# A change to a kernel

A Trainium2 kernel in raw Bass. Each change is traced through the code before it is run; then its result is given, and at the end why.

## The inputs

From the reference program:

~~~python
kernel_name = 'mk_vit_tower_d2_tok_img768_r4_accd10'
~~~

The reference program's inputs, by name, type and shape:

~~~text
x: float32 [4, 3, 224, 224]
L0_tok_conv_w: float32 [192, 3, 4, 4]
L0_tok_conv_b: float32 [192]
L0_tok_k_w: float32 [96, 192]
L0_tok_k_b: float32 [96]
L0_tok_v_w: float32 [96, 192]
L0_tok_v_b: float32 [96]
L0_tok_q_w: float32 [96, 192]
L0_tok_q_b: float32 [96]
L0_tok_proj_w: float32 [192, 96]
L0_tok_proj_b: float32 [192]
L0_attn_Wq: float32 [192, 64]
L0_attn_Wk: float32 [192, 64]
L0_attn_Wv: float32 [192, 192]
L0_attn_Wf: float32 [192, 64]
L0_attn_bf: float32 [64]
L0_attn_Wo: float32 [192, 192]
L0_attn_gamma: float32 [192]
L0_attn_beta: float32 [192]
L0_ffn_w1: float32 [192, 96]
L0_ffn_b1: float32 [96]
L0_ffn_w2: float32 [96, 8]
L0_ffn_b2: float32 [8]
L0_ffn_down_w: float32 [8, 192, 256]
L0_ffn_down_b: float32 [8, 256]
L0_ffn_up_w: float32 [8, 256, 192]
L0_ffn_gamma: float32 [192]
L0_ffn_beta: float32 [192]
L1_attn_w_qkv: float32 [576, 192]
L1_attn_w_proj: float32 [192, 192]
L1_attn_b_proj: float32 [192]
L1_ffn_w_in: float32 [1024, 192]
L1_ffn_g_in: float32 [192]
L1_ffn_w_out: float32 [192, 512]
L1_ffn_g_out: float32 [512]
~~~

## The kernel

This version passes the check below. Parts that the changes do not touch are left out, as marked.

~~~python
from contextlib import ExitStack
import concourse.bass as bass
from concourse import mybir
F32 = mybir.dt.float32
F32R = mybir.dt.float32r
BF16 = mybir.dt.bfloat16
U32 = mybir.dt.uint32
I32 = mybir.dt.int32
ACT = mybir.ActivationFunctionType
ALU = mybir.AluOpType
AX = mybir.AxisListType
B = 4
TOK = 3136
# ... lines 14 to 17 left out
NT = B * TPI
CH = 448
TPC = CH // T
CPI = TOK // CH
NC = B * CPI
# ... lines 23 to 56 left out
def mixer_phase(nc, ins, h, bns, eye, held):
    with ExitStack() as ctx:
# ... lines 59 to 124 left out
        def _(sp):
# ... lines 126 to 133 left out
            for b in range(B):
# ... lines 135 to 140 left out
                if b >= 2:
                    sp.wait_ge(pv, SLOTS * CPI * (b - 1))
                sp.dma_start(xkey[b % 2][:], ins["xkey"][b]).then_inc(key_in[b % 2], 16)
                if b >= 1:
                    sp.wait_ge(y_mm, CPI * b)
# ... lines 146 to 148 left out
        def _(pool):
# ... lines 150 to 155 left out
            def split(b):
                pool.wait_ge(x_in, 32 * (b + 1))
                if b >= 2:
                    pool.wait_ge(pv, SLOTS * CPI * (b - 1))
# ... lines 160 to 163 left out
            for g in range(NC):
# ... lines 165 to 171 left out
                if g % CPI == 3 and g // CPI + 1 < B:
                    split(g // CPI + 1)
# ... lines 174 to 199 left out
        def _(pe):
# ... lines 201 to 240 left out
            def slot_scores(g, b, j, half, passes=(0, 0, 0), run=lambda half: half):
# ... lines 242 to 246 left out
                for n, (x, y) in enumerate(((xh, yh), (xl, yh), (xh, yl))):
# ... lines 248 to 280 left out
            def chunk(g, b, nxt, after, first=False):
                todo = list(range(UNITS)) if nxt is not None else []
# ... lines 283 to 329 left out
            for b in range(B):
                chunk(b * CPI, b, (b, 1), (b, 2), first=(b == 0))
                with pe.Fori(1, CPI - 2) as c:
                    chunk(b * CPI + c, b, (b, c + 1), (b, c + 2))
                more = b + 1 < B
                chunk(b * CPI + CPI - 2, b, (b, CPI - 1), (b + 1, 0) if more else None)
                chunk(b * CPI + CPI - 1, b, (b + 1, 0) if more else None, (b + 1, 1) if more else None)
# ... lines 337 to 342 left out
        def _(dve):
# ... lines 344 to 398 left out
            def chunk(g, first=False, last=False, enter=True):
                if not last:
# ... lines 401 to 427 left out
            chunk(NC - 1, last=True)
# ... lines 429 to 438 left out
def finish_stats(nc, name, bns, mean, rstd, vtok, eps, held=(), own=None):
    with ExitStack() as ctx:
# ... lines 441 to 445 left out
        ready = sem(f"var_{name}_ready")
# ... lines 447 to 454 left out
        def _(act):
            nc.scalar.preload_act_table(ACT.Sqrt)
            act.wait_ge(ready, 1)
            nc.scalar.activation(root[:], var[:], ACT.Sqrt).then_inc(rooted, 1)
        @block.vector
        def _(dve):
# ... lines 461 to 471 left out
            nc.vector.tensor_scalar(var[:], vtok[:], eps, None, ALU.add).then_inc(ready, 1)
# ... lines 473 to 477 left out
            dve.wait_ge(ready, 1)
            dve.wait_ge(rooted, 1)
            inverse_root(nc, dve, link, rstd[:], var[:], root[:], dif[:])
def attend_route_phase(nc, ins, h, bns, mean, rstd, minus, eye, held, tile_e, tile_r, down,
# ... lines 482 to 486 left out
    with ExitStack() as ctx:
# ... lines 488 to 499 left out
        ones = sb("ones_scan", [128, CH])
        eps5 = sb("eps5", [T, TPC])
        mhalf = sb("mhalf4", [T, TPC])
# ... lines 503 to 529 left out
        before = sb("before_in3", [T, T])
# ... lines 531 to 545 left out
        top = sb("top3", [T, TPC, E])
        which = sb("which3", [T, TPC, E], U32)
# ... lines 548 to 573 left out
        names = ("w_in", "w_ready", "brow_mm", "minus_out", "xn_ready", "xtr_mm", "xn_half", "xH_out", "xL_out", "wx_in", "wx_high", "wx_low", "qk_mm", "ff_mm", "v_mm",
# ... lines 575 to 577 left out
        S = {n: sem(f"{n}_2") for n in names}
        route_names = ("w_in", "w_ready", "down_in", "high", "split", "cleared", "ranks_ready", "stat_out", "agg_out", "veps_out", "rstd_out", "off_out",
                       "half_out", "xr_ready", "rtr_mm", "rT_out", "r1_mm", "r1_out", "lg_mm", "mx_out", "lg_out",
                       "ex_out", "sel_out", "rank_mm", "pos_out", "rank_out", "idx_out", "dvec", "map_out", "filled",
                       "tail_out", "tail_in")
        R = {n: sem(f"{n}_3") for n in route_names}
# ... lines 584 to 586 left out
        def here(g):
            return 0 <= g < NC
        @block.sync
        def _(sp):
# ... lines 591 to 600 left out
            sp.wait_ge(R["w_ready"], 3 + G3)
            for n in range(E - 1):
                r0 = E * REGION + n * CH
                sp.dma_start(rows_in[r0:r0 + CH].rearrange("(p q) d -> p (q d)", p=T), zero[:]).then_inc(
                    R["filled"], 16)
            sp.wait_ge(R["map_out"], 1)
            for e in range(E):
                r0 = sp.value_load(fill[0:1, e:e + 1], min_val=0, max_val=ROWS - CH)
                sp.dma_start(rows_in[bass.ds(r0, CH)].rearrange("(p q) d -> p (q d)", p=T), zero[:]).then_inc(
                    R["filled"], 16)
            sp.wait_ge(R["filled"], 16 * (2 * E - 1))
        @block.gpsimd
        def _(pool):
            for n, (buf, value) in enumerate(((ones[:], 1.0), (eps5[:], 1e-5), (mhalf[:], -0.5),
                                              (vt[:, :, D:V1], 1.0), (qt[M:128], 0.0), (kt[M:128], 0.0),
                                              (ktok[:, :, M:128], 0.0))):
                nc.gpsimd.memset(buf, value).then_inc(S["w_ready"], 1)
                pool.wait_ge(S["w_ready"], n + 1)
            for n, (buf, value) in enumerate(((r1[KC:KC + 1], 1.0), (zero[:], 0.0),
                                              *((x[:, :, 256:ROW], 0.0) for x in xr))):
                nc.gpsimd.memset(buf, value).then_inc(R["w_ready"], 1)
                pool.wait_ge(R["w_ready"], n + 1)
            pool.wait_ge(R["w_in"], 16 * NR)
            nc.gpsimd.tensor_copy(zero[:].rearrange("p (q d) -> p q d", q=TPC)[:, :, 257], home[:, :, 2]).then_inc(
                R["w_ready"], 1)
            def factor(g):
# ... lines 627 to 629 left out
                nc.gpsimd.tensor_tensor(veps[:], agg[:, :, 1], eps5[:], ALU.add).then_inc(S["poolc"], 1)
                pool.wait_ge(S["poolc"], g + 1)
                nc.gpsimd.tensor_tensor(rst[:], veps[:], mhalf[:], ALU.pow).then_inc(S["rst_out"], 1)
            def factor_route(r):
# ... lines 634 to 636 left out
                nc.gpsimd.tensor_tensor(veps3[:], agg3[:, :, 1], eps5[:], ALU.add).then_inc(R["veps_out"], 1)
                pool.wait_ge(R["veps_out"], r + 1)
                nc.gpsimd.tensor_tensor(rstd[:, r * TPC:(r + 1) * TPC], veps3[:], mhalf[:], ALU.pow).then_inc(
                    R["rstd_out"], 1)
            def scatter(r, k):
                if k:
                    pool.wait_ge(scattered[r % G3], 16 * (2 * TPC * (r // G3) + TPC))
                else:
                    pool.wait_ge(R["tail_out"], r + 1)
# ... lines 646 to 677 left out
        def _(pe):
            pe.wait_ge(S["w_in"], 16 * 6)
            pe.wait_ge(S["w_ready"], 8)
# ... lines 681 to 683 left out
            pe.wait_ge(S["w_ready"], 9)
            for c in range(2):
                mm = pe.matmul(pqk[0:KC, 0:D], ones[0:KC, 0:KC], wo[:, c, :], start=(c == 0), stop=(c == 1))
            mm.then_inc(S["brow_mm"], 1)
            pe.wait_ge(S["w_ready"], 10)
# ... lines 689 to 697 left out
            def project(g):
# ... lines 699 to 701 left out
                for dst, cols, done in ((pff, slice(128, 256), "ff_mm"), (pqk, slice(0, 128), "qk_mm")):
                    steps_ = ((wxh[:, 0, cols], xh[:, 0, :]), (wxh[:, 0, cols], xl[:]), (wxl[:, 0, cols], xh[:, 0, :]),
                              (wxh[:, 1, cols], xh[:, 1, :]), (wxl[:, 1, cols], xh[:, 1, :]))
                    for n, (w, x) in enumerate(steps_):
                        mm = pe.matmul(dst[:, 0:CH], w, x, start=(n == 0), stop=(n == 4))
                    mm.then_inc(S[done], 1)
            def values(g):
                if g:
                    pe.wait_ge(S["hh_out"], g)
                wh, wl = wxh[:, :, 256:256 + D], wxl[:, :, 256:256 + D]
                for q in range(TPC):
                    ts = slice(q * T, (q + 1) * T)
                    steps_ = ((xh[:, 0, ts], wh[:, 0]), (xh[:, 0, ts], wl[:, 0]), (xl[:, ts], wh[:, 0]),
                              (xh[:, 1, ts], wh[:, 1]), (xh[:, 1, ts], wl[:, 1]))
                    for n, (x, w) in enumerate(steps_):
# ... lines 717 to 729 left out
            def attend(g, tiles):
                reset = g % CPI == 0
# ... lines 732 to 843 left out
        def _(act):
# ... lines 845 to 918 left out
            act.wait_ge(S["w_ready"], 10)
# ... lines 920 to 967 left out
        def _(dve):
# ... lines 969 to 971 left out
            dve.wait_ge(S["w_ready"], 7)
            for c in range(2):
                ts = nc.vector.tensor_scalar(betb[:, c, :], ones[0:KC, 0:T], bet[:, c:c + 1], None, ALU.mult)
            ts.then_inc(S["w_ready"], 1)
# ... lines 976 to 979 left out
            ts.then_inc(S["w_ready"], 1)
# ... lines 981 to 984 left out
            ts.then_inc(S["w_ready"], 1)
# ... lines 986 to 1019 left out
            def scan(g):
                dve.wait_ge(S["gate_out"], 2 * g + 2)
                nc.vector.tensor_tensor_scan(cum[:], ones[:], gates[:], 0.0 if g % CPI == 0 else tail[:],
# ... lines 1023 to 1062 left out
            links = [0]
            def link(ins):
                links[0] = links[0] + 1
                ins.then_inc(R["dvec"], 1)
                dve.wait_ge(R["dvec"], links[0])
            def softmax_head(r):
                logit = plg.rearrange("p (q e) -> p q e", q=TPC)
                dve.wait_ge(R["lg_mm"], r + 1)
                nc.vector.tensor_reduce(peak[:, :, 0], logit, AX.X, ALU.max).then_inc(R["mx_out"], 1)
                dve.wait_ge(R["mx_out"], r + 1)
                nc.vector.tensor_tensor(lg[:], logit, peak[:].broadcast_to([T, TPC, E]),
# ... lines 1074 to 1079 stand in the diff
                link(mx)
                nc.vector.tensor_tensor(both[:], top[:, :, 0:1], top[:, :, 1:2], ALU.add)
            def choose(r):
                for q in range(TPC):
                    mx = nc.vector.max_index(which[:, q, :], top[:, q, :], ex[:, q, :])
                link(mx)
                link(nc.vector.tensor_tensor(pick[:], number[:].unsqueeze(1).unsqueeze(1).broadcast_to([T, TPC, 2, E]),
                                             which[:, :, 0:2].unsqueeze(3).broadcast_to([T, TPC, 2, E]), ALU.is_equal))
                nc.vector.tensor_tensor(sel[:], pick[:, :, 0, :], pick[:, :, 1, :], ALU.add).then_inc(R["sel_out"], 1)
            def share(r):
                link(nc.vector.scalar_tensor_tensor(both[:], total[:], 1e-8, both[:], ALU.mult, ALU.add))
                if r >= 2:
                    dve.wait_ge(R["tail_in"], 2 * r - 2)
                nc.vector.tensor_scalar(ticket[r % 2][:, :, :, 1], home[:, :, 0:2], float(r * CH), None, ALU.add)
                link(nc.vector.reciprocal(both[:], both[:]))
                nc.vector.tensor_tensor(ticket[r % 2][:, :, :, 0], top[:, :, 0:2], both[:].broadcast_to([T, TPC, 2]),
                                        ALU.mult).then_inc(R["tail_out"], 1)
# ... lines 1097 to 1112 left out
            def map_tiles():
# ... lines 1114 to 1120 left out
                link(nc.vector.tensor_tensor_scan(cumul[:], ones[0:T, 0:E], need[:], 0.0, ALU.mult, ALU.add))
# ... lines 1122 to 1145 left out
            nc.vector.tensor_copy(all_rows[:], ones[0:T, 0:T]).then_inc(R["ranks_ready"], 1)
            for g in range(NC + 3):
# ... lines 1148 to 1155 left out
                if here(g - 1):
                    add_out(g - 1, 1)
                    take_stats(g - 1)
                if here(g - 3):
                    take_rank(g - 3)
                if here(g + 1):
                    low_x(g + 1)
                if here(g):
                    sums_out(g)
                if here(g - 1):
# ... lines 1166 to 1172 stand in the diff
                    gate_in(g + 1)
                    elu_in(g + 1)
                if here(g):
                    sums_stats(g, (0, 1))
                if here(g + 1):
                    scan(g + 1)
                    elu_out(g + 1)
                if g >= NC and g - NC < 2:
                    split_low(g - NC)
                if here(g - 2):
                    softmax_head(g - 2)
                if here(g + 1):
                    q_and_k(g + 1)
# ... lines 1186 to 1191 stand in the diff
        rows_in = nc.dram_tensor("rows_in", [ROWS, ROW], F32, kind="Internal").ap()
        rows_out = nc.dram_tensor("rows_out", [2 * NTOK + 2 * CH, D], F32, kind="Internal").ap()
        with ExitStack() as inner:
            sbi, _, _ = allocator(nc, inner)
            tile_e = sbi("tile_e", [1, 64], I32)
            tile_r = sbi("tile_r", [1, 64], I32)
            down = sbi("down", [128, E, 4, HID], F32R)
            route_sems = []
            attend_route_phase(nc, ins, h, bns, mean, rstd, minus, eye, route_sems, tile_e, tile_r,
                               down, rows_in, scattered, brow_in)
            tile_phase(nc, ins, eye, down, tile_e, tile_r, rows_in, rows_out, held + route_sems, returned)
        attention_and_ffn_phase(nc, ins, h, bns, mean, rstd, var, minus, eye, rows_out, out)
def tile_phase(nc, ins, eye, down, tile_e, tile_r, rows_in, rows_out, held, returned):
    with ExitStack() as ctx:
# ... lines 1206 to 1222 left out
        py = [ps(f"py3_{i}", [T, 2, 512]) for i in range(2)]
        names = ("w_in", "xtr_mm", "xT_out", "xL_out", "down_mm", "z_out", "zl_out", "up_mm", "y_out", "y2_out", "high", "split",
                 "tail_out", "other_out")
        S = {n: sem(f"{n}_3b") for n in names}
# ... lines 1227 to 1230 left out
        def tiles(eng, tile):
# ... lines 1232 to 1236 left out
            for t in range(NTILE - 4, NTILE):
                tile(t, t % 4, t // 2, last=(t == NTILE - 1), enter=(t < NTILE - 2))
# ... lines 1239 to 1241 left out
        def _(sp):
# ... lines 1243 to 1246 left out
            def load(t, i):
                src = rows(rows_in, t)
                if after(t, 2):
                    sp.wait_ge(S["w_in"], 16)
                    sp.wait_ge(S["xtr_mm"], t - 1)
                    sp.wait_ge(S["tail_out"], t - 1)
# ... lines 1253 to 1260 left out
            def tile(t, r, n, last=False, enter=True):
# ... lines 1262 to 1278 left out
        def _(pe):
# ... lines 1280 to 1289 left out
            def down_product(t, i, n):
                pe.wait_ge(wd_in[i], 16 * (n + 1))
                pe.wait_ge(S["xL_out"], t + 1)
                for m in range(2):
# ... lines 1294 to 1298 left out
                    for s_, (w, x) in enumerate(steps_):
                        mm = pe.matmul(pz[m][:, 0:CH], wd[i][:, w, cols], x, start=(s_ == 0), stop=(s_ == 4))
                    mm.then_inc(S["down_mm"], 1)
            def up(t, i):
# ... lines 1303 to 1309 left out
                for q in range(TPC):
                    cols = slice(q * T, (q + 1) * T)
                    for m in range(2):
                        for n, (zz, w) in enumerate(((zh, uph), (zl, uph), (zh, upl))):
# ... lines 1314 to 1318 left out
            def tile(t, r, n, last=False, enter=True):
                i = r % 2
                if not last:
# ... lines 1322 to 1329 left out
        def _(act):
# ... lines 1331 to 1347 left out
            def take_y(t, r, n):
                act.wait_ge(S["tail_out"], t + 1)
# ... lines 1350 to 1356 left out
            def tile(t, r, n, last=False, enter=True):
                i = r % 2
                if not last:
# ... lines 1360 to 1383 left out
        def _(dve):
# ... lines 1385 to 1389 left out
            def take_tail(t, r, n):
                dve.wait_ge(x_in[r % 2], 16 * (n + 1))
                if after(t, 4):
                    dve.wait_ge(returned[r % 2], 16 * TPC * (n - 1))
                if r % 2:
                    nc.vector.tensor_scalar(other[:], xb[1][:, :, 257], float(2 * NTOK), float(CH), ALU.is_ge,
                                            ALU.mult).then_inc(S["other_out"], 1)
                nc.vector.tensor_copy(gate[r][:], xb[r % 2][:, :, 256:257])
                if r % 2:
                    dve.wait_ge(S["other_out"], n + 1)
                    nc.vector.tensor_tensor(home[r][:], xb[1][:, :, 257], other[:], ALU.add).then_inc(S["tail_out"], 1)
                else:
                    nc.vector.tensor_copy(home[r][:], xb[0][:, :, 257]).then_inc(S["tail_out"], 1)
# ... lines 1403 to 1408 left out
                                            ALU.subtract).then_inc(S["zl_out"], 1)
            def take_y(t, r, n):
                dve.wait_ge(S["tail_out"], t + 1)
                if after(t, 2):
                    dve.wait_ge(returned[r % 2], 16 * TPC * n)
                dve.wait_ge(S["up_mm"], 2 * t + 1)
                for q in range(2):
                    ts = nc.vector.tensor_scalar(yb[r % 2][:, q, :], py[r % 2][:, 0, q * D:(q + 1) * D],
                                                 gate[r][:, q, :], None, ALU.mult)
                ts.then_inc(S["y_out"], 1)
# ... lines 1419 to 1427 stand in the diff
                dve.wait_ge(S["high"], half + 1)
                lo = upl[:, half * E:(half + 1) * E, :]
                nc.vector.tensor_tensor(lo, lo.bitcast(F32), uph[:, half * E:(half + 1) * E, :].bitcast(F32),
                                        ALU.subtract).then_inc(S["split"], 1)
            take_tail(0, 0, 0)
            take_low(0, 0)
            split_low(0)
            split_low(1)
            tiles(dve, tile)
            take_y(NTILE - 1, (NTILE - 1) % 4, (NTILE - 1) // 2)
def attention_and_ffn_phase(nc, ins, h, bns, mean, rstd, var, minus, eye, rows_out, out):
# ... lines 1439 to 1441 left out
    RB = D - 128
    LATE = CPI + 2
    RING = LATE + 1
    COLS = (slice(0, 128), slice(128, D))
    ROWS4 = (128, RB)
    with ExitStack() as ctx:
# ... lines 1448 to 1451 left out
        eps5 = sb("eps5_3", [T, TPC])
        mhalf = sb("mhalf_3", [T, TPC])
# ... lines 1454 to 1470 left out
        wl = sb("wl4", [128, 2, 2 * D], F32R)
# ... lines 1472 to 1478 left out
        xTB = sb("xTB4", [RB + 1, RING, CH])
# ... lines 1480 to 1483 left out
        sums = [sb(f"sums4_{i}", [128, 3, CPI]) for i in range(2)]
        nrm = sb("nrm4", [128, 3])
        knrm = sb("knrm4", [RB, 1])
        spare = sb("spare4", [RB, 1])
# ... lines 1488 to 1492 left out
        kvT = [sb(f"kvT4_{i}", [r, r]) for i, r in enumerate(ROWS4)]
        wimg = sb("wimg4", [128, 2, D])
# ... lines 1495 to 1497 left out
        pg = [pgram[:, 0:D], pgram[:, D:D + RB]]
# ... lines 1499 to 1507 left out
        ones = sb("ones5", [128, 128])
# ... lines 1509 to 1511 left out
        mhalf5 = sb("mhalf5", [T, NT])
# ... lines 1513 to 1544 left out
        names = ("e_in", "w_in", "w_ready", "xa_out", "stat_out", "agg_out", "veps_out",
                 "rst_out", "off_out", "nrm_out", "dvec3", "hm_out", "stat4_out", "agg4_out", "veps4_out", "rst4_out",
                 "off4_out", "xn_ready", "xtr_mm", "xH_out", "xL_out", "xT_out", "qk_mm", "b_sum", "a_sum",
                 "g_mm", "g_out", "gt_mm", "gt_out", "t2_mm", "t2_out", "kv_mm", "kv_out", "m1_mm", "m1_out",
                 "wi_mm", "wi_out", "o_mm", "h_out", "dvec", "split")
        S = {n: sem(f"{n}_4") for n in names}
        names5 = ("w_in", "gin_in", "set", "wc", "wsum_mm", "wsc_out", "ready", "xq_out", "xtr_mm", "xT_out", "in_mm", "up_mm",
                  "sg_out", "y_out", "yg_out", "ssq_out", "r2_in", "r2_out", "yq_out", "ytr_mm", "yT_out", "o_mm",
                  "o_out", "stored", "dvec", "dvec2", "xg_out", "am_out", "fac_in", "fac_out", "scaled", "d2_out",
                  "xr_out", "yr_out", "s2_out", "ya_out")
        F = {n: sem(f"{n}_5") for n in names5}
        out_t = out.rearrange("b (t p) d -> p (b t) d", p=T)
        first_in = [sem(f"first_in{i}_4") for i in range(4)]
# ... lines 1558 to 1564 stand in the diff
        def here(g):
            return 0 <= g < NC
        @block.sync
        def _(sp):
# ... lines 1569 to 1576 stand in the diff
            sp.dma_start(gout[:], ins["gout5"]).then_inc(F["gin_in"], 16)
            def store(g):
                sp.wait_ge(F["o_out"], 2 * g + 2)
                sp.dma_start(out_t[:, g * TPC:(g + 1) * TPC, :], ho).then_inc(F["stored"], 16)
            for g in range(NC):
                store(g)
# ... lines 1583 to 1596 stand in the diff
                else:
                    pool.wait_ge(S["xa_out"], g + 1)
                r0 = k * NTOK + g * CH
                nc.gpsimd.dma_start(acc[g % 4], rows_out[r0:r0 + CH].rearrange("(q p) d -> p q d", p=T),
                                    accum_op=ALU.add).then_inc((first_in, both_in)[k][g % 4], 16)
            def add_bet(g):
                nc.gpsimd.dma_start(h[:, g * TPC:(g + 1) * TPC, :], bet.unsqueeze(1).broadcast_to([T, TPC, D]),
                                    accum_op=ALU.add).then_inc(bet_in[g % 4], 16)
            def factor(g):
                pool.wait_ge(S["agg_out"], g + 1)
                nc.gpsimd.tensor_tensor(veps[:], agg[:, :, 1], eps5[:], ALU.add).then_inc(S["veps_out"], 1)
                pool.wait_ge(S["veps_out"], g + 1)
                if g >= 1:
                    pool.wait_ge(S["nrm_out"], g)
                nc.gpsimd.tensor_tensor(rst[:], veps[:], mhalf[:], ALU.pow).then_inc(S["rst_out"], 1)
            def factor4(g):
                pool.wait_ge(S["agg4_out"], g + 1)
                nc.gpsimd.tensor_tensor(veps4[:], agg4[:, :, 1], eps5[:], ALU.add).then_inc(S["veps4_out"], 1)
                pool.wait_ge(S["veps4_out"], g + 1)
# ... lines 1616 to 1632 stand in the diff
            def weigh(g, pair):
                for q in (2 * pair, 2 * pair + 1):
                    if g:
                        pool.wait_ge(F[("ya_out", "yr_out")[pair]], g)
                    pool.wait_ge(F["y_out"], g * TPC + q + 1)
                    nc.gpsimd.tensor_tensor(yg5[:, q, :], y[:, q, :], gout[:], ALU.mult).then_inc(F["yg_out"], 1)
            def root_of(g):
                pool.wait_ge(F["r2_in"], g + 1)
                nc.gpsimd.tensor_tensor(r2[:], ms2[:], mhalf5[:, 0:TPC], ALU.pow).then_inc(F["r2_out"], 1)
            factor5(0, slice(0, HEAD))
            pool.wait_ge(F["gin_in"], 32)
            for g in range(NC):
                weigh(g, 0)
                weigh(g, 1)
                root_of(g)
                if g in (AFTER, AFTER + 1):
                    half = HEAD + (g - AFTER) * (NT - HEAD) // 2
                    factor5(1 + g - AFTER, slice(half, half + (NT - HEAD) // 2))
# ... lines 1651 to 1657 stand in the diff
                    pe.wait_ge(S["xT_out"], g)
                    pe.wait_ge(S["xL_out"], g)
                for q in range(TPC):
                    for i in range(2):
                        mm = pe.transpose(ptr[:, i, q * T:(q + 1) * T], xn[g % 2][:, q, i * 128:(i + 1) * 128],
                                          eye[0:T, 0:T])
                mm.then_inc(S["xtr_mm"], 1)
            def gram(g, b, c):
                if c == 0 and b:
                    pe.wait_ge(S["g_out"], b)
                for q in range(TPC):
                    for i in range(2):
                        mm = pe.matmul(pg[i], xn[g % 2][:, q, i * 128:(i + 1) * 128],
                                       xn[g % 2][:, q, (0, 128)[i]:D], start=(c == 0 and q == 0),
                                       stop=(c == CPI - 1 and q == TPC - 1), skip_group_check=True)
                mm.then_inc(S["g_mm"], 1)
            def q_and_k(g, b, c):
                for m in range(3):
# ... lines 1676 to 1684 left out
                    steps = ((wh[:, 0, cols], xh[:, 0, :]), (wh[:, 0, cols], xl[:]), (wl[:, 0, cols], xh[:, 0, :]),
                             (wh[:, 1, cols], xh[:, 1, :]), (wl[:, 1, cols], xh[:, 1, :]))
                    for n, (w, x) in enumerate(steps):
                        mm = pe.matmul(pqk[m % 2][:, 0:CH], w, x, start=(n == 0), stop=(n == 4))
                    mm.then_inc(S["qk_mm"], 1)
            def map_half(n, r, bank):
                if n % CPI == 0 and r == 0:
                    pe.wait_ge(S["wi_out"], n // CPI + 1)
                for i in range(2):
                    ts = slice((2 * r + i) * T, (2 * r + i + 1) * T)
                    dst = po[0:T, bank, i * D:(i + 1) * D]
                    pe.matmul(dst, xTA[:, n % RING, ts], wimg[:, 0, :], start=True, stop=False,
                              skip_group_check=True)
                    mm = pe.matmul(dst, xTB[:, n % RING, ts], wimg[0:RB + 1, 1, :], start=False, stop=True,
# ... lines 1699 to 1716 left out
            def keys_map(b):
                pe.wait_ge(S["gt_out"], b + 1)
                for i in range(2):
                    for c, k in enumerate(ROWS4):
# ... lines 1721 to 1723 left out
            def values_map(b):
                pe.wait_ge(S["t2_out"], b + 1)
                for i in range(2):
                    for c, k in enumerate(ROWS4):
# ... lines 1728 to 1731 left out
            def project_map(b):
                pe.wait_ge(S["kv_out"], b + 1)
                for i, k in enumerate(ROWS4):
                    mm = pe.matmul(two(i, D), kvT[i][:], wpT[0:k, i, :], start=True, stop=True, skip_group_check=True)
                mm.then_inc(S["m1_mm"], 1)
            def image_map(b):
                pe.wait_ge(S["m1_out"], b + 1)
                for i in range(2):
                    for c, k in enumerate(ROWS4):
                        mm = pe.matmul(two(i, D), wq[0:k, c, COLS[i]], m1[0:k, c, :],
# ... lines 1742 to 1748 stand in the diff
                          skip_group_check=True).then_inc(F["wsum_mm"], 1)
            def transpose_in(g):
                if g == 0:
                    pe.wait_ge(S["xT_out"], NC)
                    pe.wait_ge(S["xL_out"], NC)
                elif g <= APART:
                    pe.wait_ge(F["xT_out"], g)
                    pe.wait_ge(F["yT_out"], max(2 * g - 3, 0))
                else:
                    pe.wait_ge(F["xT_out"], g)
# ... lines 1759 to 1786 left out
            def enter(g):
                pe.wait_ge(F["xT_out"], g + 1)
                if g == 0:
                    pe.wait_ge(F["ready"], 3)
                    pe.wait_ge(S["a_sum"], 2 * NC)
                    pe.wait_ge(S["b_sum"], NC)
                    pe.wait_ge(S["g_out"], B)
                into(g, 0)
            def outof(g, pair):
                if 2 * g + pair:
                    pe.wait_ge(F["o_out"], 2 * g + pair)
                pe.wait_ge(F["yT_out"], 2 * g + 2)
                for i in range(2):
                    q = 2 * pair + i
                    for k in range(4):
# ... lines 1802 to 1808 stand in the diff
                    values_map(b - 1)
                if b and c == 2:
                    image_map(b - 1)
                transposes(s)
                if b and c == 0:
                    turn_gram(b - 1)
                gram(s, b, c)
                if b and c == 0:
                    keys_map(b - 1)
                if b and c == 1:
                    project_map(b - 1)
                if s >= LATE:
                    map_out(s - LATE)
# ... lines 1822 to 1827 stand in the diff
            keys_map(B - 1)
            map_late(NC - LATE, 1)
            enter(0)
            values_map(B - 1)
            map_late(NC - LATE + 1, 0)
            into(0, 1)
            project_map(B - 1)
            map_late(NC - LATE + 1, 1)
            into(0, 2)
            image_map(B - 1)
# ... lines 1838 to 1841 left out
            for g in range(1, NC):
                late = NC - CPI + g - 1
# ... lines 1844 to 1866 left out
        def _(act):
# ... lines 1868 to 1885 left out
                act.wait_ge(S["off4_out"], g + 1)
                if g >= 2:
                    act.wait_ge(S["g_mm"], g - 1)
                for cols, src in ((slice(0, D), slice(0, D)), (slice(D, 256), slice(128, D))):
                    for q in range(TPC):
                        t = g * TPC + q
                        ac = nc.scalar.activation(xn[g % 2][:, q, cols], h[:, t, src], ACT.Identity,
                                                  bias=off4[:, q:q + 1], scale=rst4[:, q:q + 1])
                ac.then_inc(S["xn_ready"], 1)
            def high(g):
# ... lines 1896 to 1901 stand in the diff
                nc.scalar.copy(xTA[:, g % RING, :], ptr[:, 0, 0:CH])
                nc.scalar.copy(xTB[0:RB, g % RING, :], ptr[0:RB, 1, 0:CH]).then_inc(S["xT_out"], 1)
            def magnitudes(g, c, m):
                act.wait_ge(S["qk_mm"], 3 * g + m + 1)
                if g or m:
                    act.wait_ge(S["a_sum"], 2 * g + m // 2)
                nc.scalar.activation(junk, pqk[0][:, 0:CH], ACT.Abs,
                                     accum_out=sums[g // CPI % 2][:, m, c:c + 1]).then_inc(S["a_sum"], 1)
            rows_entered(0)
            for s in range(-LEAD, NC):
                b, c = divmod(s, CPI)
# ... lines 1913 to 1923 left out
                if s >= 0:
                    magnitudes(s, c, 2)
                    if c == CPI - 1:
                        act.wait_ge(S["g_mm"], CPI * (b + 1))
# ... lines 1928 to 1930 left out
                        nc.scalar.copy(gsb[0:RB, 1, 128:D], pg[1][0:RB, :]).then_inc(S["g_out"], 1)
# ... lines 1932 to 1986 left out
        def _(dve):
            def sum_stats(g):
                dve.wait_ge(both_in[g % 4], 16 * (g // 4 + 1))
# ... lines 1990 to 2048 left out
            def gram_turned(b):
                dve.wait_ge(S["gt_mm"], b + 1)
                nc.vector.tensor_copy(gsb[0:RB, 1, 0:128], psol[128 - RB:128, 0:128]).then_inc(S["gt_out"], 1)
                dve.wait_ge(S["a_sum"], 2 * CPI * (b + 1))
                dve.wait_ge(S["b_sum"], CPI * (b + 1))
# ... lines 2054 to 2058 left out
                nc.vector.tensor_tensor(scale[0:RB, 1:2], nrm[0:RB, 1:2], knrm[:], ALU.mult)
            def keys_mapped(b):
                dve.wait_ge(S["t2_mm"], b + 1)
                for i, r in enumerate(ROWS4):
                    cp = nc.vector.tensor_copy(t2[0:r, i, :], two(i, D))
                cp.then_inc(S["t2_out"], 1)
            def values_mapped(b):
                dve.wait_ge(S["kv_mm"], b + 1)
                for i, r in enumerate(ROWS4):
                    tt = nc.vector.tensor_tensor(kvT[i][:], two(i, r), heads[0:r, 0:r], ALU.mult)
                tt.then_inc(S["kv_out"], 1)
            def map_projected(b):
                dve.wait_ge(S["m1_mm"], b + 1)
                for i, r in enumerate(ROWS4):
                    ts = nc.vector.tensor_scalar(m1[0:r, i, :], two(i, D), scale[0:r, i:i + 1], None, ALU.mult)
                ts.then_inc(S["m1_out"], 1)
            def image_mapped(b):
                dve.wait_ge(S["wi_mm"], b + 1)
                for i, r in enumerate(ROWS4):
                    cp = nc.vector.tensor_copy(wimg[0:r, i, :], two(i, D))
                cp.then_inc(S["wi_out"], 1)
            def split_weights():
# ... lines 2081 to 2084 left out
                for dst, src in ((slice(0, D), slice(0, D)), (slice(D, 256), slice(D + 128, 2 * D)),
                                 (slice(256, 2 * D), slice(D, D + 128))):
                    nc.vector.tensor_tensor(wl[:, 0, dst], wT[:, 0, src], wh[:, 0, dst].bitcast(F32), ALU.subtract)
                    tt = nc.vector.tensor_tensor(wl[0:64, 1, dst], wT[0:64, 1, src], wh[0:64, 1, dst].bitcast(F32),
                                                 ALU.subtract)
                tt.then_inc(S["split"], 1)
            steps5 = [0]
            def link5(ins):
                steps5[0] = steps5[0] + 1
                ins.then_inc(F["dvec"], 1)
                dve.wait_ge(F["dvec"], steps5[0])
            def sum_weights():
                dve.wait_ge(F["w_in"], 32)
                link5(nc.vector.memset(wsum[:], 0.0))
                nc.vector.tensor_reduce(wsum[0:KC, 0:1], win, AX.XY, ALU.add, apply_absolute_value=True)
# ... lines 2100 to 2110 stand in the diff
                link5(nc.vector.tensor_scalar(win, win, MAGIC, 1.0, ALU.subtract, ALU.min))
                nc.vector.tensor_scalar(winq[:], win, -1.0, None, ALU.max).then_inc(F["ready"], 1)
                link5(nc.vector.tensor_scalar(wout, wout, wsc[:, 3:4], MAGIC, ALU.mult, ALU.add))
                link5(nc.vector.tensor_scalar(wout, wout, MAGIC, 1.0, ALU.subtract, ALU.min))
                nc.vector.tensor_scalar(woutq[:], wout, -1.0, None, ALU.max).then_inc(F["ready"], 1)
                dve.wait_ge(F["ready"], 3)
            def finish(n, cols):
                nc.vector.tensor_tensor(mean[:, cols], bns[:, cols, 1], bns[:, cols, 4], ALU.add)
                nc.vector.tensor_tensor(dif[:, cols], bns[:, cols, 1], bns[:, cols, 4], ALU.subtract)
                link5(nc.vector.tensor_tensor(var[:, cols], bns[:, cols, 2], bns[:, cols, 5], ALU.add))
# ... lines 2121 to 2195 left out
            def result(g, pair):
                if pair == 0 and g:
                    dve.wait_ge(F["stored"], 16 * g)
                dve.wait_ge(F["d2_out"], g + 1)
                dve.wait_ge(F["o_mm"], 2 * g + pair + 1)
                for i in range(2):
                    q = 2 * pair + i
                    st = nc.vector.scalar_tensor_tensor(ho[:, q, :], po[0:T, 1, i * D:(i + 1) * D], d2[:, q:q + 1],
                                                        h[:, g * TPC + q, :], ALU.mult, ALU.add)
                st.then_inc(F["o_out"], 1)
# ... lines 2206 to 2213 stand in the diff
                if s >= CPI and c == 1:
                    values_mapped(b - 1)
                if s >= CPI and c == 2:
                    image_mapped(b - 1)
                if s >= 0:
                    low(s)
                if s >= CPI and c == 0:
                    gram_turned(b - 1)
                if here(s + 2):
                    offset(s + 2)
                if here(s + 3):
                    sum_stats(s + 3)
                if s >= CPI and c == 0:
                    keys_mapped(b - 1)
                if s >= CPI and c == 1:
                    map_projected(b - 1)
                if here(s + 2):
                    add_moe(s + 2)
                if s >= LATE:
                    add_out(s - LATE)
                if here(s + 2):
                    offset4(s + 2)
                if s >= 0:
# ... lines 2237 to 2242 stand in the diff
                if s == NC - 2:
                    dve.wait_ge(F["gin_in"], 32)
                    weigh_in(0)
                    largest_in(0)
                if s == NC - 1:
                    quant_in(0)
                    weigh_in(1)
                    largest_in(1)
            gram_turned(B - 1)
            add_half(NC - LATE, 0, 0)
# ... lines 2253 to 2270 left out
            for g in range(1, NC):
                late = NC - CPI + g - 1
# ... lines 2273 to 2316 left out
def kernel(**inputs):
    import numpy as np
    import concourse.bacc as bacc
    from concourse.bass_utils import run_bass_kernel_spmd as run
    f = {k: np.ascontiguousarray(v) for k, v in inputs.items()}
    lay = {}
    x = f["x"].reshape(B, 3, 56, 4, 56, 4).transpose(0, 1, 3, 5, 2, 4).reshape(B, 48, TOK)
    x1 = np.ones((B, X1, TOK), np.float32)
    x1[:, 0:48] = x
    lay["xT"] = x1
    keys = np.zeros((B, KT * 128, LO), np.float32)
    tok = np.concatenate([np.arange(j * 128, j * 128 + 128) + i * KEYS_A for j in range(KT // 2) for i in range(2)]
                         + [np.arange(KT // 2 * 128, KEYS_A)])
    keys[:, 0:TOK, 0:X1] = x1.transpose(0, 2, 1)[:, tok]
    lay["xkey"] = keys.reshape(B, KT, 128, LO).transpose(0, 2, 1, 3)
    conv = np.zeros((D, X1), np.float32)
    conv[:, 0:48] = f["L0_tok_conv_w"].reshape(D, 48)
    conv[:, 48] = f["L0_tok_conv_b"]
    lay["conv"] = conv.reshape(2, KC, X1).transpose(1, 0, 2)
    w = np.stack([f["L0_tok_q_w"].T, f["L0_tok_k_w"].T, f["L0_tok_v_w"].T])
    lay["wqkv"] = w.reshape(3, 2, KC, 96).transpose(2, 0, 1, 3)
    lay["bqkv"] = np.stack([f["L0_tok_q_b"], f["L0_tok_k_b"], f["L0_tok_v_b"]])[None]
    projT = np.zeros((96, D + 1), np.float32)
    projT[:, 0:D] = f["L0_tok_proj_w"].T
    lay["projT"] = projT
    projb = np.ones((1, D + 1), np.float32)
    projb[0, 0:D] = f["L0_tok_proj_b"]
    lay["projb"] = projb
    e48 = np.zeros((1, 128), np.float32)
    e48[0, 48] = e48[0, LO + 48] = 1.0
    lay["e48"] = e48
    lay["eye"] = np.eye(128, dtype=np.float32)
    def pieces(w, n=2):
        return w.reshape(n, w.shape[0] // n, -1).transpose(1, 0, 2)
    lay["bff"] = np.concatenate([f["L0_attn_bf"], f["L0_attn_bf"]])[:, None]
    lay["wo2"] = pieces(f["L0_attn_Wo"])
    lay["gam2"] = f["L0_attn_gamma"].reshape(2, KC).T
    lay["bet2"] = f["L0_attn_beta"].reshape(2, KC).T
    lay["sgn"] = np.repeat(np.float32([1.0, -1.0]), 64)[:, None]
    lay["mask"] = np.triu(np.ones((T, T), np.float32))
    E = 8
    def parts(w):
        return np.stack([w[0:128], np.concatenate([w[128:D], w[128:D]], 0)], 1)
    lay["w1"] = pieces(f["L0_ffn_w1"])
    lay["b1"] = f["L0_ffn_b1"][:, None]
    lay["wx"] = parts(np.concatenate([f["L0_attn_Wq"], f["L0_attn_Wk"], f["L0_attn_Wf"], f["L0_attn_Wf"],
                                      f["L0_attn_Wv"]], 1))
    lay["w2"] = np.concatenate([f["L0_ffn_w2"], f["L0_ffn_b2"][None]], 0)
    lay["down"] = parts(f["L0_ffn_down_w"].transpose(1, 0, 2).reshape(D, E * 256)).reshape(128, 2, E, 256)
    lay["downb"] = f["L0_ffn_down_b"].reshape(E * 2, 128).T
    lay["up"] = f["L0_ffn_up_w"].reshape(E, 2, 128, D).transpose(2, 0, 1, 3)
    lay["gam3"] = np.broadcast_to(f["L0_ffn_gamma"], (T, D))
    lay["bet3"] = np.broadcast_to(f["L0_ffn_beta"], (T, D))
    token = np.arange(T)[:, None] + T * np.arange(TPC)[None, :]
    spare = 2 * NTOK + TPC * np.arange(T)[:, None] + np.arange(TPC)[None, :]
    lay["home"] = np.stack([token, token + NTOK, spare], 2).astype(np.float32)
    lay["before"] = np.triu(np.ones((T, T), np.float32), 1)
    lay["number"] = np.broadcast_to(np.arange(E, dtype=np.float32), (T, E))
    lay["region"] = np.broadcast_to(np.arange(E, dtype=np.float32) * REGION, (T, E))
    lay["steps"] = np.broadcast_to(np.arange(64, dtype=np.float32), (T, 64))
    lay["wT4"] = parts(f["L1_attn_w_qkv"].T)
    lay["wq4"] = parts(f["L1_attn_w_qkv"][0:D])
# ... lines 2379 to 2384 stand in the diff
    lay["gout5"] = np.broadcast_to(f["L1_ffn_g_out"], (T, 512))
    nc = bacc.Bacc("TRN2", target_bir_lowering=False, num_devices=1)
    arrays, ins = {}, {}
    for name, a in lay.items():
        a = np.ascontiguousarray(a)
        arrays[f"in_{name}"] = a
        ins[name] = nc.dram_tensor(f"in_{name}", a.shape, mybir.dt.from_np(a.dtype), kind="ExternalInput").ap()
    out = nc.dram_tensor("out_0", (B, TOK, D), F32, kind="ExternalOutput").ap()
    vit_tower(nc, ins, out)
    r = run(nc, [arrays], core_ids=[0])
    return r.results[0]["out_0"]
~~~

## The check

Each version is built for the chip and then run in the instruction-level simulator with its race detector on. The run must end, and the outputs must be finite and agree with the reference within bounds. A version can fail by a data race, a semaphore race, a deadlock, NaN or inf, wrong values, a read of memory that it has not written, or a refusal by the build. The simulator fills memory that was never written with NaN and refuses most reads of bytes that still belong to an earlier tile. The race detector takes semaphore waits and drains, with what follows from them, as order. Queue order serves between TensorE's matmuls and transposes, except in the row-tile case below; on another engine it does not order a compute instruction's write after an earlier compute instruction's read, whatever the distance. It also counts as data races, when nothing orders them, two engines on one PSUM bank and 32-partition quadrant, reads included; two matmuls from different row tiles of one tiling mode into one bank and quadrant; and two Pool instructions in which different Q7 cores both read or both write the same 16 partitions, the cores being counted from each operand's start partition. A wait on an engine's compute instruction covers its earlier compute instructions. Most reads of SBUF or PSUM bytes last written under another tensor's name are refused, padding included.

## Change 1, to the kernel above

~~~diff
--- before.py
+++ after.py
@@ -1074,6 +1074,8 @@
                                         ALU.subtract).then_inc(R["lg_out"], 1)
             def largest(r):
                 dve.wait_ge(R["ex_out"], r + 1)
+                if r:
+                    dve.wait_ge(R["tail_out"], r)
                 nc.vector.tensor_reduce(total[:, :, 0], ex[:], AX.X, ALU.add)
                 for q in range(TPC):
                     mx = nc.vector.max(top[:, q, :], ex[:, q, :])
@@ -1166,7 +1168,8 @@
                     offset(g - 1)
                 if here(g - 3):
                     places(g - 3)
-                    share(g - 3)
+                    if g >= NC:
+                        share(g - 3)
                 if g == NC + 2:
                     map_tiles()
                 if here(g + 1):
@@ -1186,6 +1189,8 @@
                 if here(g):
                     sums_stats(g, (2, 3))
                     sums_aggr(g)
+                    if here(g - 3):
+                        share(g - 3)
 def expert_phases(nc, ins, h, bns, mean, rstd, var, minus, eye, held, scattered, brow_in, returned, out):
     with ExitStack() as ctx:
         sb, ps, sem = allocator(nc, ctx)
@@ -1419,9 +1424,10 @@
             def tile(t, r, n, last=False, enter=True):
                 i = r % 2
                 if not last:
-                    take_tail(t + 1, (r + 1) % 4, n + i)
                     take_low(t + 1, 1 - i)
                 lower(t, r)
+                if not last:
+                    take_tail(t + 1, (r + 1) % 4, n + i)
                 if not isinstance(t, int) or t > 0:
                     take_y(t - 1, (r - 1) % 4, n + i - 1)
             def split_low(half):
@@ -1558,7 +1564,7 @@
         both_in = [sem(f"both_in{i}_4") for i in range(4)]
         bet_in = [sem(f"bet_in{i}_4") for i in range(4)]
         block = ctx.enter_context(nc.Block())
-        NW = 5
+        NW = 6
         LEAD = 5
         AFTER = CPI + 1
         APART = CPI + 1
@@ -1569,8 +1575,9 @@
             sp.dma_start(gam, ins["gam3"]).then_inc(S["e_in"], 16)
             sp.dma_start(bet, ins["bet3"]).then_inc(S["e_in"], 16)
             for dst, name in ((wT, "wT4"), (wq, "wq4"), (wpT, "wpT4"), (heads[:], "heads"),
-                              (wimg[RB:RB + 1, 1, :], "bproj4")):
+                              (wimg[RB:RB + 1, 1, :], "bproj4"), (xTB[RB:RB + 1], "unit")):
                 sp.dma_start(dst, ins[name]).then_inc(S["w_in"], 16)
+            sp.wait_ge(both_in[0], 16)
             sp.dma_start(win, ins["win5"]).then_inc(F["w_in"], 16)
             sp.dma_start(wout, ins["wout5"]).then_inc(F["w_in"], 16)
             sp.dma_start(gin[:], ins["gin5"]).then_inc(F["gin_in"], 16)
@@ -1583,14 +1590,12 @@
             sp.wait_ge(F["stored"], 16 * NC)
         @block.gpsimd
         def _(pool):
-            for n, (buf, value) in enumerate(((eps5[:], 1e-5), (mhalf[:], -0.5), (xTB[RB:RB + 1], 1.0),
-                                              (wl[64:128, 1, :].bitcast(F32), 0.0))):
-                nc.gpsimd.memset(buf, value).then_inc(S["w_ready"], 1)
-                pool.wait_ge(S["w_ready"], n + 1)
-            nc.gpsimd.memset(ones[:], 1.0).then_inc(F["set"], 1)
-            pool.wait_ge(F["set"], 1)
-            nc.gpsimd.memset(mhalf5[:], -0.5).then_inc(F["set"], 1)
-            pool.wait_ge(F["set"], 2)
+            def constants(which):
+                for n, (buf, value) in which:
+                    nc.gpsimd.memset(buf, value).then_inc(S["w_ready"], 1)
+                    pool.wait_ge(S["w_ready"], n + 1)
+            filled = list(enumerate(((eps5[:], 1e-5), (mhalf[:], -0.5), (wl[64:128, 1, :].bitcast(F32), 0.0))))
+            constants(filled[0:2])
             def add_rows(g, k):
                 if k:
                     pool.wait_ge(first_in[g % 4], 16 * (g // 4 + 1))
@@ -1616,17 +1621,25 @@
                 if g >= 1:
                     pool.wait_ge(S["xn_ready"], g)
                 nc.gpsimd.tensor_tensor(rst4[:], veps4[:], mhalf[:], ALU.pow).then_inc(S["rst4_out"], 1)
-            pool.wait_ge(S["e_in"], 32)
             for s in range(-LEAD, NC):
                 if here(s + 5):
                     add_rows(s + 5, 0)
+                if here(s + 4):
+                    add_rows(s + 4, 1)
                 if here(s + 3):
                     factor(s + 3)
+                if s == -LEAD:
+                    pool.wait_ge(S["e_in"], 32)
                 if here(s + 5):
                     add_bet(s + 5)
-                    add_rows(s + 5, 1)
                 if here(s + 2):
                     factor4(s + 2)
+                if s == 1 - LEAD:
+                    constants(filled[2:3])
+                if s == -1:
+                    nc.gpsimd.memset(ones[:], 1.0).then_inc(F["set"], 1)
+            nc.gpsimd.memset(mhalf5[:], -0.5).then_inc(F["set"], 1)
+            pool.wait_ge(F["set"], 2)
             def factor5(n, cols):
                 pool.wait_ge(F["fac_in"], min(n + 1, 2))
                 nc.gpsimd.tensor_tensor(fac[:, cols], var[:, cols], mhalf5[:, cols], ALU.pow).then_inc(F["fac_out"], 1)
@@ -1651,7 +1664,7 @@
         @block.tensor
         def _(pe):
             pe.wait_ge(S["w_in"], 16 * NW)
-            pe.wait_ge(S["w_ready"], 4)
+            pe.wait_ge(S["w_ready"], 3)
             def transposes(g):
                 pe.wait_ge(S["xn_ready"], g + 1)
                 if g:
@@ -1742,7 +1755,7 @@
                                        start=(c == 0), stop=(c == 1), skip_group_check=True)
                 mm.then_inc(S["wi_mm"], 1)
             def weights_summed():
-                pe.wait_ge(F["set"], 2)
+                pe.wait_ge(F["set"], 1)
                 pe.wait_ge(F["wc"], 1)
                 pe.matmul(po[:, 0, 448:449], ones[:], wsum[:, 0:1], start=True, stop=True, skip_group_check=True)
                 pe.matmul(po[:, 1, 448:449], ones[:], wsum[:, 1:2], start=True, stop=True,
@@ -1802,7 +1815,6 @@
                         mm = pe.matmul(po[0:T, 1, i * D:(i + 1) * D], yT[:, k, q * T:(q + 1) * T], woutq[:, k, :],
                                        start=(k == 0), stop=(k == 3), skip_group_check=True)
                 mm.then_inc(F["o_mm"], 1)
-            weights_summed()
             for s in range(NC):
                 b, c = divmod(s, CPI)
                 if b and c == 1:
@@ -1822,6 +1834,8 @@
                 if s == 0:
                     pe.wait_ge(S["split"], 4)
                 q_and_k(s, b, c)
+                if s == 0:
+                    weights_summed()
             turn_gram(B - 1)
             transpose_in(0)
             map_late(NC - LATE, 0)
@@ -1896,6 +1910,8 @@
                 act.wait_ge(S["xtr_mm"], g + 1)
                 nc.scalar.copy(xh[:, :, :], ptr[:, :, 0:CH]).then_inc(S["xH_out"], 1)
             def copies(g):
+                if g == 2:
+                    act.wait_ge(F["ready"], 3)
                 if g >= RING:
                     act.wait_ge(S["o_mm"], 2 * (g - RING) + 2)
                 act.wait_ge(S["xL_out"], g + 1)
@@ -2100,11 +2116,11 @@
                 nc.vector.tensor_reduce(wsum[:, 1:2], wout, AX.XY, ALU.add,
                                         apply_absolute_value=True).then_inc(F["wc"], 1)
                 nc.vector.tensor_copy(eyeb[:], eye[:]).then_inc(F["ready"], 1)
+            def round_weights():
                 dve.wait_ge(F["wsum_mm"], 1)
                 nc.vector.tensor_scalar(wsc[:, 0:1], po[:, 0, 448:449], 1.0 / (2 * HID * D), 1e-5, ALU.mult, ALU.max)
                 nc.vector.tensor_scalar(wsc[:, 1:2], po[:, 1, 448:449], 1.0 / (HID * D), 1e-5, ALU.mult,
                                         ALU.max).then_inc(F["wsc_out"], 1)
-            def round_weights():
                 dve.wait_ge(F["wsc_out"], 1)
                 link5(nc.vector.reciprocal(wsc[:, 2:4], wsc[:, 0:2]))
                 link5(nc.vector.tensor_scalar(win, win, wsc[0:KC, 2:3], MAGIC, ALU.mult, ALU.add))
@@ -2206,8 +2222,6 @@
             dve.sem_inc(S["h_out"], 2)
             dve.wait_ge(S["w_in"], 16 * NW)
             split_weights()
-            sum_weights()
-            round_weights()
             dve.wait_ge(S["e_in"], 32)
             for s in range(-3, NC):
                 b, c = divmod(s, CPI)
@@ -2237,6 +2251,10 @@
                     dve.wait_ge(S["qk_mm"], 3 * s + 2)
                     nc.vector.tensor_reduce(sums[b % 2][:, 1, c:c + 1], pqk[1][:, 0:CH], AX.X, ALU.add,
                                             apply_absolute_value=True).then_inc(S["b_sum"], 1)
+                if s == -1:
+                    sum_weights()
+                if s == 0:
+                    round_weights()
                 if s == NC - 3:
                     dve.wait_ge(S["b_sum"], s + 1)
                     finish(0, slice(0, HEAD))
@@ -2379,6 +2397,7 @@
     lay["wpT4"] = parts(f["L1_attn_w_proj"].T)
     lay["heads"] = np.kron(np.eye(8, dtype=np.float32), np.ones((16, 16), np.float32))
     lay["bproj4"] = f["L1_attn_b_proj"][None]
+    lay["unit"] = np.ones((1, CPI + 3, CH), np.float32)
     lay["win5"] = pieces(f["L1_ffn_w_in"].T)
     lay["wout5"] = pieces(f["L1_ffn_w_out"].T, 4)
     lay["gin5"] = np.broadcast_to(f["L1_ffn_g_in"], (T, D))
~~~

### Trace

1. Hunks in order.
- `largest`: adds a wait on `tail_out` for `r >= 1`.
- Route loop: `share(g - 3)` stays mid-iteration only for `g >= NC`. Otherwise it moves behind `sums_aggr(g)`.
- `tile` (DVE, tile_phase): `take_tail(t + 1)` goes behind `lower(t)`.
- `NW` 5→6, with a new `unit` DMA into `xTB[RB:RB+1]`.
- SP waits `both_in[0] >= 16` before loading `win` and `wout`.
- Pool: three constants instead of four, the third at s=-4. `e_in` wait moved, `add_rows(.,1)` one step later, `ones` at s=-1, `mhalf5` after the loop.
- PE: `w_ready` 3, `set` 1, `weights_summed` after `q_and_k(0)`.
- ACT: `copies(2)` waits `ready` 3.
- DVE: `sum_weights` at s=-1, `round_weights` (now with the `wsc` part) at s=0.
- Host: `unit` added.

2. Could `largest(r)` overwrite `top`, `total` or `both` before `share(r-1)` reads them? The lines calling `largest` are left out (1148 to 1155, at the head of the loop body); none of the printed lines after `softmax_head` calls it. With `largest(g-3)` at the head, r=1 runs at g=4 and `share(0)` at the end of g=3. `share(0)` raises `tail_out` to 1 on its last instruction, and `dve.wait_ge(R["tail_out"], r)` asks for 1. At g=NC, `largest(NC-3)` asks for NC-3, supplied by `share(NC-4)` at the end of g=NC-1.

3. Is each `share` called once? For g=3..NC-1, `here(g)` and `here(g - 3)` hold, giving r=0..NC-4. For g=NC..NC+2 the mid call gives NC-3..NC-1, before `map_tiles`. The `link` counter is emitted in program order, so its counts stay right.

4. Did the mid-iteration link order something else on DVE, such as `gate_in` writes after an earlier `scan` read? For g=0,1,2 no `share` ran even before, and the same pairs existed, so they have other waits. Inputs of `share` are `total`, `both`, `top`, `home`. `softmax_head` writes only `peak` and `lg`.

5. Can the later `tail_out` deadlock? Pool's `scatter(r, 0)` waits `tail_out >= r+1`. `offset(g - 1)` precedes the old `share` and uses the route statistics, so Pool had to serve `factor_route(g-1)` before that scatter already. `share` itself waits only for `tail_in >= 2r-2`, tickets of r-2. The remaining path is reuse of `xr`: with G3=2, ACT filling `xr` for g-1 would need scatter g-3, which now waits for the end of DVE iteration g. G3's value and the ACT order are left out. With three slots the need is g-4, whose `share` ended in g-1. No printed line makes a cycle.

6. tile_phase: does `lower(t)` depend on `take_tail(t+1)`? SP's load of tile t waits `tail_out >= t-1`. `take_low(t+1)` needs load t+1, hence `tail_out >= t`, i.e. tile t-1, taken in DVE tile t-2. ACT's `take_y(t-1)` needs `tail_out >= t`, equally old. The `returned` wait for tile t+1 concerns tile t-3, whose y was issued before. `other` is rewritten after `x_in`, whose load waited for `tail_out`, covering the earlier read. No cycle and no lost order.

7. `unit`: `RING = LATE + 1 = CPI + 3`, and the host array is `(1, CPI + 3, CH)`, F32 like `xTB`. The destination `xTB[RB:RB+1]` is [1, RING, CH]. Six `w_in` DMAs match `NW = 6`; PE waits 96 before `map_half` reads row RB. ACT writes only `xTB[0:RB]`.

8. Pool constants: n=0,1 then 2, each waited. PE's `w_ready >= 3` therefore covers the `wl` memset. That memset starts at partition 64, so its cores differ from those of full-height operands. Before it the only compute that Pool ran in this block was waited memsets (`factor(0)` comes at s=-3), and its own wait precedes later ones. Order on both sides exists.

9. `add_rows(g,1)` runs at s=g-4 and DVE's `sum_stats(g)` at s=g-3; Pool gets there before `factor(g)`. Range s=-4..NC-5 covers every g. `first_in[g%4]` is waited before k=1, so the two accumulates on `acc` stay ordered. `add_bet(0)` follows `e_in >= 32`; `add_rows` reads neither `bet` nor `gam`.

10. SP wait `both_in[0] >= 16`: could g=4 contribute? `add_rows(4,0)` waits `xa_out >= 5`, and `acc[0]` can be refilled only after DVE's read of g=0, which waited 16. The threshold is met by g=0's DMA alone. Pool reaches it at s=-4 without `win`.

11. PE/DVE cycle around weights: DVE s=-1 gives `wc`. Pool's s=-1 needs `agg_out` 3 and `agg4_out` 2, both DVE s=-1 work ahead of `sum_weights`; then `ones` gives `set` 1. PE passes `q_and_k(0)` with an ACT sum and DVE's `low(0)`, then raises `wsum_mm`. DVE takes `round_weights` after its b_sum reduction for s=0. `copies(2)` waits for `ready` 3, from DVE s=0, and PE s=0 does not need slot 2. No cycle in printed lines.

12. `set`: `mhalf5` no longer follows a direct wait on `ones`. Pool's later `factor` waits depend on DVE past s=0, which passed `wsum_mm`, hence PE's `set >= 1`. No second increment can meet it.

13. PSUM: `po` banks 0 and 1, column 448, are written at s=0. DVE reads them after `wsum_mm`. PE's next write, at s=LATE, waits `wi_out`, a later DVE instruction, so the read is covered. In-place rounding of `win` after its reduce goes through `wc`, PE and `wsum_mm`.

14. Why `copies(2)` waits: `win` and `wout` appear to be views. If they lie on ring slots, slot 0 is now written by `copies(0)` while they are in use. Formerly `xL_out`, behind rounding, covered all slots. The allocation lines are left out. By size, ten slots of 448 are 4480 words; `win` (2048) and `wout` (768) total 2816 and fit in slots 2..9 (3584). The wait at g == 2 matches such a layout.

15. Weighing: every printed ordering closes. The riskiest access is ACT's ring write over staged weights, closed by `act.wait_ge(F["ready"], 3)` if the views start at slot 2. Next is the `xr` ring depth. The forecast is a pass, with a race or deadlock in the unseen lines as the alternative.

Verdict before the run: it passes the check (chance of passing: 75 in 100).

### Result

The version passed the check. It also gave the right result on a Trainium2 chip.

## Why change 1 passed

A near version failed with a data race:

~~~text
RaceCondition: Single-core race (core 0)
WRITE(top3) without proper synchronization with prior op READ(top3) which is DVE instruction #1334, but this WRITE is only synchronized with DVE instructions through #1333.
Prior Instruction I-11026 : DVE TensorTensor wait:S[dvec_3]>=7 out=[dt.float32@ticket3_0_set:[[16, 112], [2, 8]]] in=[dt.float32@top3_set:[[32, 112], [8, 4], [1, 2]], dt.float32@both3_set:[[4, 112], [1, 4], [0, 2]]] op=AluOpType.mult  update:S[tail_out_3]++1
Current Instruction I-11031 : DVE Max out=[dt.float32@top3_set:[[32, 112], [1, 8]]] in=[dt.float32@ex_set:[[32, 112], [1, 8]]] 
~~~

From that version to this one (the hunks that bear on the fault; 6 others are left out):

~~~diff
--- before.py
+++ after.py
@@ -1075,4 +1075,6 @@
             def largest(r):
                 dve.wait_ge(R["ex_out"], r + 1)
+                if r:
+                    dve.wait_ge(R["tail_out"], r)
                 nc.vector.tensor_reduce(total[:, :, 0], ex[:], AX.X, ALU.add)
                 for q in range(TPC):
~~~

The easiest place to break is the reuse of `top`. `share` now closes a loop iteration, and its last instruction reads `top[:, :, 0:2]`. `largest` of the next round rewrites `top` with `nc.vector.max`. Both are VectorE instructions, and by the stated check queue order there does not order a write after an earlier read.

The near version lacks `if r: dve.wait_ge(R["tail_out"], r)`. Its message names exactly this pair: I-11026, the multiply that reads `top3` and raises `tail_out_3`, and I-11031, the Max that writes `top3`. The write was synchronized only through #1333, while the read is #1334. The added wait asks for the increment carried by that reading instruction, so it covers #1334.

In the kernel before the change, `share(g - 3)` stood mid-iteration. For g = 3 to NC + 1, `softmax_head(g - 2)` followed it, and its `dve.wait_ge(R["mx_out"], r + 1)` on a later VectorE instruction covered the read before the next `largest`.

`total` and `both` need no new wait: a `link` after the last read of `total` covers it, and `link(mx)` precedes the new write of `both`. The deciding rule comes from the check and the message. The version with the wait passed the simulator and gave the right result on the chip; the near version on the chip is not run.

The trace in hindsight. The forecast was right. Step 2 decided it: `share(0)` "raises `tail_out` to 1 on its last instruction" and the wait asks for 1. Step 2 placed `largest` at the loop head by assumption; the message's ids, I-11026 then I-11031, fit that. Step 4 tested the removed order but did not name the `mx_out` wait that had protected `top`. Step 15 gave first rank to the ring write rather than to `top`, where the near version broke. Steps 5 (`xr` depth) and 14 (views on ring slots) rested on left-out lines; the pass settles that neither breaks this version, not the layout guessed in 14.

To carry over. When a VectorE block that ends by reading a buffer is moved to just before the block that rewrites it, check for a wait on the increment of the reading instruction or of a later VectorE compute instruction, or for an explicit drain. List which waits used to stand between the two.
